# A change to a kernel

A Trainium2 kernel in raw Bass. Each change is traced through the code before it is run; then its result is given, and at the end why.

## The inputs

From the reference program:

~~~python
kernel_name = 'mk_perceiver_d1_seqx_r2_4b3488'
~~~

The reference program's inputs, by name, type and shape:

~~~text
x: float32 [32, 64, 512]
ctx_1024: float32 [32, 1601, 512]
L0_xattn_w_sim: float32 [1536]
L0_xattn_b_sim: float32 [1]
L0_xattn_W_qv: float32 [2048, 512]
L0_xattn_b_qv: float32 [512]
L0_attn_Wq: float32 [512, 512]
L0_attn_bq: float32 [512]
L0_attn_Wk: float32 [512, 512]
L0_attn_bk: float32 [512]
L0_attn_Wv: float32 [512, 512]
L0_attn_bv: float32 [512]
L0_attn_Wm: float32 [512, 512]
L0_attn_bm: float32 [512]
L0_ffn_w_router: float32 [8, 512]
L0_ffn_w1_stack: float32 [8, 512, 512]
L0_ffn_w2_stack: float32 [8, 512, 512]
L0_ffn_ws1: float32 [1024, 512]
L0_ffn_ws2: float32 [512, 1024]
~~~

## The kernel

This version passes the check below. Parts that the changes do not touch are left out, as marked.

~~~python
from contextlib import ExitStack
import concourse.bass as bass
from concourse import mybir
F32 = mybir.dt.float32
I32 = mybir.dt.int32
U32 = mybir.dt.uint32
F32R = mybir.dt.float32r
ALU = mybir.AluOpType
ACT = mybir.ActivationFunctionType
AX = mybir.AxisListType.X
P = 128
B, S, D = 32, 64, 512
J = 1601
T = B * S // P
KD = D // P
# ... lines 16 to 24 left out
FS = 1024
KF = FS // P
E, F = 8, 512
GT = (2 * B * S) // P + E - 1
# ... lines 29 to 34 stand in the diff
EPS = 1e-5
SCALE = float(HD) ** 0.5
MASKED = -1.0e12
BIG = 3.0e38
def perceiver_layer(nc, x, ctx_n, ctx_t, w1, w23, b_sim, w_qv, b_qv, wq, wk, wv, wm, b_qk, bv, bm,
# ... lines 40 to 43 left out
    with ExitStack() as stack:
        def sb(name, shape, dt=F32):
            return stack.enter_context(nc.sbuf_tensor(name, shape, dt))
        def sem(name):
            return stack.enter_context(nc.semaphore(name))
# ... lines 49 to 54 left out
        row_a = sb("row_a", [P, D])
        row_b = sb("row_b", [P, D])
        w23c = sb("w23c", [P, 2, KD])
        bqkc = sb("bqkc", [P, 2, KD])
        bsim = sb("bsim", [P, 1])
# ... lines 60 to 78 left out
        ARENA = 42528
        SPLIT = 21 * KD * P * 2
        with nc.sbuf_tensor("arena", [P, ARENA + T * D], F32) as arena:
            pass
        with nc.sbuf_tensor("raw_weights", [P, 4, KD, D], F32) as raw_weights:
# ... lines 84 to 87 left out
        with nc.sbuf_tensor("raw_ws2", [P, KF, D], F32) as raw_ws2:
            pass
        split_ws2 = sb("split_ws2", [P, 2, KF, D], F32R)
        sb("arena_rest", [P, ARENA + T * D - WS - 2 * KF * D])
        X = arena[:, ARENA:].rearrange("p (t d) -> p t d", d=D)
        used = [0]
        def at(lo):
            used[0] = lo
# ... lines 96 to 114 left out
        w_qv_sb = carve(4 * KD, D)
# ... lines 116 to 118 left out
        hc = carve(D)
        hc2 = carve(D)
# ... lines 121 to 152 left out
        ws2_sb = carve(KF, D)
        ws2_p = split_ws2[:, 1], split_ws2[:, 0]
# ... lines 155 to 157 left out
        raw_ws1 = raw_weights[:, 0:2].rearrange("p a k d -> p (a k d)").rearrange("p (k n) -> p k n", n=FS)
        ws1_lo = as_split(carve(KD, FS))
        at(4 * KD * D + 2 * D)
        ws1_hi = as_split(carve(KD, FS))
        ws1_p = ws1_hi, ws1_lo
        shT_p = [as_split(carve(KF, 2 * P)) for _ in range(2)]
        h2T_p = [as_split(carve(KD, 2 * P)) for _ in range(2)]
        relu = [row_a[:, :], row_b[:, :]]
# ... lines 166 to 194 left out
        inter = row_a[:, :]
        h2_l = row_b[:, :]
        h2T_l = [xgT, interT]
        shT_l = [arena[:, lo:lo + KF * P].rearrange("p (k n) -> p k n", n=P)
                 for lo in (6 * KD * D, 6 * KD * D + 3 * D)]
        assert KF * P == 2 * D
# ... lines 201 to 207 left out
        def group_bank(p, g):
            return bank(5 if isinstance(p, int) and p == 0 and g == 2 else 1 + g)
# ... lines 210 to 216 stand in the diff
        rows_in = sem("rows_in")
        w1_in, w2_in, wr_in = (sem(n) for n in ("w1_in", "w2_in", "wr_in"))
        pool_step, consts_ready = sem("pool_step"), sem("consts_ready")
        pool_go = sem("pool_go")
        dve_step = sem("dve_step")
        stats_ready = sem("stats_ready")
        var_ready, std_ready, ln_ready = sem("var_ready"), sem("std_ready"), sem("ln_ready")
        hc_ready, c_ready, hc2_ready, xb_ready = (
            sem(n) for n in ("hc_ready", "c_ready", "hc2_ready", "xb_ready"))
# ... lines 226 to 253 left out
        ws1_split, ws2_split, wsl_in = sem("ws1_split"), sem("ws2_split"), sem("wsl_in")
        ws1_in, ws2_in = sem("ws1_in"), sem("ws2_in")
# ... lines 256 to 269 left out
        x_v = x.rearrange("(t p) d -> p t d", p=P)
        out_v = out.rearrange("(t p) d -> p t d", p=P)
        block = stack.enter_context(nc.Block())
# ... lines 273 to 283 stand in the diff
                        src = ctx_t[bass.ds(2 * t + h, 1), k].rearrange("o p n -> p (o n)")
                        sp.dma_start(ctxT[h][:, k, :], src).then_inc(ctxT_in[k], 16)
            def load_ctx_N(t, first):
                for q in range(NP):
                    if not first:
                        sp.wait_ge(pv_done, NP * t + (q + 1 - NP))
                    for h in range(2):
                        one = ctx_n[bass.ds(2 * t + h, 1)].rearrange("o j d -> (o j) d")
                        if q < NP - 1:
                            n = JM // (NP - 1)
                            main = one[0:JM * P].rearrange("(p c) d -> p c d", c=JM)
                            sp.dma_start(ctxN[h][:, n * q:n * (q + 1), :],
# ... lines 296 to 307 stand in the diff
                    sp.dma_start(X[:, TX:TY, :], x_v[:, TX:TY, :]).then_inc(x_in[0], 16)
# ... lines 309 to 314 stand in the diff
            sp.wait_ge(sim_done, KD * (T))
            for dst, src in zip(w_raw, (wq, wk, wv, wm)):
                sp.dma_start(dst, src.rearrange("(k p) n -> p k n", p=P)).then_inc(attnw_in, 16)
            sp.wait_ge(c_ready, T)
            sp.dma_start(row_a[:, :], bv.partition_broadcast(P)).then_inc(rows_in, 16)
            sp.wait_ge(xb_ready, T)
            sp.dma_start(row_b[:, :], bm.partition_broadcast(P)).then_inc(rows_in, 16)
            sp.wait_ge(feats_done, T)
            sp.dma_start(raw_ws2[:, :, :], ws2t.rearrange("(k p) n -> p k n", p=P)).then_inc(ws2_in, 16)
# ... lines 324 to 331 left out
            sp.dma_start(raw_ws1, ws1t.rearrange("(k p) n -> p k n", p=P)).then_inc(ws1_in, 16)
# ... lines 333 to 337 left out
            for i in range(2):
                r = slice(TH // 2 * i, TH // 2 * (i + 1))
                sp.wait_ge(x3_ready, TH // 2 * (i + 1))
                sp.dma_start(away[:, r, :], X[:, r, :]).then_inc(x3_out[i], 16)
# ... lines 342 to 371 left out
            for lo, hi, dst, src in ((1, 1 + KD, ws1_sb, ws1t), (1 + KD, 1 + KD + KF, ws2_sb, ws2t)):
                with sp.Fori(lo, hi) as n:
                    for i in range(2):
                        slots(2 * n + i, i)
                    k = bass.ds(n - lo, 1)
                    sp.dma_start(dst[:, k, :], src.rearrange("(k p) n -> p k n", p=P)[:, k, :]).then_inc(wsl_in, 16)
            with sp.Fori(1 + KD + KF, GP - 1) as n:
# ... lines 379 to 383 left out
            sp.dma_start(X[:, 0:TH, :], x3_away.rearrange("(t p) d -> p t d", p=P)).then_inc(x3_back, 16)
            with sp.Fori(0, T - 2) as t:
                sp.wait_ge(mix_ready, t + 1)
                sp.dma_start(out_v[:, bass.ds(t, 1), :], X[:, bass.ds(t, 1), :]).then_inc(out_sem, 16)
            for t in (T - 2, T - 1):
                sp.wait_ge(mix_ready, t + 1)
                sp.wait_ge(x3_ready, t + 1)
                sp.dma_start(out_v[:, t:t + 1, :], X[:, t:t + 1, :]).then_inc(out_sem, 16)
            sp.wait_ge(out_sem, 16 * T)
        @block.gpsimd
        def _(pool):
# ... lines 395 to 407 left out
                                    base=-S, pattern=[[-1, S]], channel_multiplier=1).then_inc(consts_ready, 1)
            def copies(t, first):
# ... lines 410 to 419 stand in the diff
            pool.wait_ge(pv_done, NP * (T))
            for i in range(2):
                nc.gpsimd.memset(Kbd[i], 0.0).then_inc(kbd_zero, 1)
            pool.wait_ge(feats_done, T)
# ... lines 424 to 445 stand in the diff
            nc.gpsimd.iota(iota_k, pattern=[[P, T]], base=0, channel_multiplier=0,
# ... lines 447 to 449 left out
            with pool.Fori(0, T // 2) as n:
                for i in range(2):
# ... lines 452 to 454 left out
                    pool.sem_inc(pool_go, 1)
# ... lines 456 to 461 left out
            def gather(n, i, first):
                if not first:
                    pool.wait_ge(mix_ready, 4 * (n - 1) + i + 1)
                    pool.sem_inc(pool_go, 1)
# ... lines 466 to 468 left out
                pool.sem_inc(pool_go, 1)
# ... lines 470 to 475 left out
            with pool.Fori(1, T // 4) as n:
# ... lines 477 to 479 left out
        def _(act):
            def copy(o, i):
                return nc.scalar.activation(o, i, ACT.Copy)
            def sqrt_of_var(s, lo=0, hi=T):
                act.wait_ge(var_ready, s + 1)
                nc.scalar.activation(var[:, lo:hi], var[:, lo:hi], ACT.Sqrt).then_inc(std_ready, 1)
# ... lines 486 to 492 left out
            def normed_copy(t, i, first=False):
                act.wait_ge(qT_ready, KD * (t + 1))
# ... lines 495 to 508 stand in the diff
                for h in range(2):
                    r = slice(S * h, S * (h + 1))
                    nc.scalar.activation(bexp[r, :],
# ... lines 512 to 533 stand in the diff
            stage_a(T - 2, 0)
            stage_a(T - 1, 1, more=False)
# ... lines 536 to 542 stand in the diff
            def h1_high(t, i, n):
                act.wait_ge(h1T_done, t + 1)
                if n is not None:
# ... lines 546 to 554 left out
            def keys(t, i, n, first):
# ... lines 556 to 558 left out
                for h in range(HG):
                    r = slice(HD * h, HD * (h + 1))
# ... lines 561 to 575 left out
            def stage_b(n, now, last, first=False, second=False, more=True):
                a = 2 * n
                if last:
                    pt_copy(a - 2, second)
                    exp_probs(a - 1, False)
                    attn_high(a - 2, 0, second)
                    pt_copy(a - 1, False)
                if now:
# ... lines 584 to 590 stand in the diff
                    h1_high(a + 2, 0, n + 1)
# ... lines 592 to 596 left out
            for i in range(1, 4):
# ... lines 598 to 604 stand in the diff
            def router(t, i, first, source=None):
# ... lines 606 to 609 left out
            stage_b(T // 2 - 1, True, True, more=False)
# ... lines 611 to 638 left out
            def shared(p, more=True):
                relu_of(p, 0)
                relu_of(p, 1)
                if more:
# ... lines 643 to 650 left out
            with act.Fori(3, TR // 2 - 1) as n:
                for i in range(2):
                    router(2 * n + i, i, False)
            for i in range(2):
# ... lines 655 to 661 stand in the diff
            relu_of(0, 2)
# ... lines 663 to 665 left out
            for t in range(TR, T):
# ... lines 667 to 673 left out
            with act.Fori(1, TA // 2 - 1) as p:
                shared(p)
            shared(TA // 2 - 1, more=False)
# ... lines 677 to 686 left out
            with act.Fori(1, GT) as g:
# ... lines 688 to 708 left out
        def _(dve):
# ... lines 710 to 715 left out
            def finish_norm(s, count, lo=0, hi=T):
                r = slice(lo, hi)
                dve.wait_ge(stats_ready, count)
                step(v.tensor_tensor(mean[:, r], stats[:, r, 1], stats[:, r, 4], ALU.add))
                step(v.tensor_scalar(mean[:, r], mean[:, r], 0.5, None, ALU.mult))
                step(v.tensor_tensor(dmean[:, r], stats[:, r, 1], stats[:, r, 4], ALU.subtract))
                step(v.tensor_tensor(dmean[:, r], dmean[:, r], dmean[:, r], ALU.mult))
                step(v.tensor_tensor(var[:, r], stats[:, r, 2], stats[:, r, 5], ALU.add))
                step(v.scalar_tensor_tensor(var[:, r], dmean[:, r], D / 4.0, var[:, r], ALU.mult, ALU.add))
                v.tensor_scalar(var[:, r], var[:, r], 1.0 / D, EPS, ALU.mult, ALU.add).then_inc(var_ready, 1)
                dve.wait_ge(std_ready, s + 1)
                step(v.reciprocal(rstd[:, r], var[:, r]))
                v.scalar_tensor_tensor(nmr[:, r], mean[:, r], -1.0, rstd[:, r], ALU.mult, ALU.mult
                                       ).then_inc(ln_ready, 1)
                dve.wait_ge(ln_ready, s + 1)
            def x_tile(t):
                return X[:, bass.ds(t, 1), :].rearrange("p o d -> p (o d)")
            def normed(o, t):
# ... lines 734 to 743 stand in the diff
                r = slice(S * h, S * (h + 1))
                step(v.memset(same_batch[r, r], 1.0))
            step(v.tensor_copy(causal[S:P, :], causal_b[S:P, :]))
            def norm_a(t, first):
                if not first:
# ... lines 749 to 754 stand in the diff
            def queries(t, first):
                dve.wait_ge(hcT_done, t + 1)
                if not first:
                    dve.wait_ge(sim_done, KD * (t))
                for k in range(KD):
                    v.tensor_scalar(qT[:, k, :], bank(4)[:, P * k:P * (k + 1)], w23c[:, 1, k:k + 1],
                                    w23c[:, 0, k:k + 1], ALU.mult, ALU.add).then_inc(qT_ready, 1)
            def maxima(t, first):
                dve.wait_ge(sim_done, KD * (t + 1))
                if not first:
                    dve.wait_ge(exp_done, t)
                    dve.wait_ge(bexp_ready, 3 * t)
                    dve.wait_ge(mxb_done, t)
                v.reduce_max(smax, ps[:, 0:4, :].rearrange("p a b -> p (a b)")[:, 0:J], AX).then_inc(max_ready, 1)
                dve.wait_ge(max_ready, t + 1)
                v.tensor_scalar(nsmax, smax, -1.0, None, ALU.mult).then_inc(nmax_ready, 1)
                dve.wait_ge(c_ready, t + 1)
                v.scalar_tensor_tensor(smx, smax, cdot, bsim[:, :], ALU.add, ALU.add).then_inc(smx_ready, 1)
                dve.wait_ge(smx_ready, t + 1)
                v.tensor_scalar(diag, ident[:, :], smx, None, ALU.mult).then_inc(diag_ready, 1)
            def batch_max(t, first):
                dve.wait_ge(mxb_done, t + 1)
                if not first:
                    dve.wait_ge(bexp_ready, 3 * t)
                for h in range(2):
                    r = slice(S * h, S * (h + 1))
                    v.reduce_max(bmax[r, :], bank(6)[r, S * h:S * (h + 1)], AX).then_inc(bmax_ready, 1)
                dve.wait_ge(bmax_ready, 2 * (t + 1))
                v.tensor_scalar(nbmax, bmax, -1.0, None, ALU.mult).then_inc(nbmax_ready, 1)
            def batch_weights(t, first):
                dve.wait_ge(bexp_ready, 3 * (t + 1))
                if not first:
                    dve.wait_ge(hb_done, t)
                v.reciprocal(brec, bsum).then_inc(brec_ready, 1)
                dve.wait_ge(brec_ready, t + 1)
                v.tensor_scalar(bmat, same_batch[:, :], ecol, brec, ALU.mult, ALU.mult).then_inc(bmat_ready, 1)
            def exp_copies(t, first):
                for g in (1, 3):
                    dve.wait_ge(et_done, 4 * t + g + 1)
                    if not first and g == 1:
                        dve.wait_ge(pv_done, NP * (t))
                    if g == 1:
                        v.tensor_copy(ET[:, 4:8, :].rearrange("p a b -> p (a b)"), bank(1)).then_inc(et_dve, 1)
                    else:
                        v.tensor_copy(ET[0:JT, JM, :], bank(3)[0:JT, 0:P]).then_inc(et_dve, 1)
            def attended(t, first):
                dve.wait_ge(exp_done, t + 1)
                v.reciprocal(rs, erow).then_inc(rs_ready, 1)
                dve.wait_ge(pv_done, NP * (t + 1))
                dve.wait_ge(rs_ready, t + 1)
                if not first:
                    dve.wait_ge(hqT_done, t)
                v.tensor_scalar(hq, bank(7), rs, None, ALU.mult).then_inc(hq_ready, 1)
            def features(t, i):
                dve.wait_ge(hb_done, t + 1)
                v.tensor_copy(hbar[:, :, :], bank(6).rearrange("p (k b s) -> p k b s", k=KD, b=2)[:, :, :, 0]
                              ).then_inc(hbar_ready, 1)
                dve.wait_ge(F1_ready, t + 1)
# ... lines 813 to 826 stand in the diff
            def other_chunks(t):
                for k in range(1, KD):
                    combined(t, k)
            def residual_a(t):
                dve.wait_ge(feats_done, t + 1)
                dve.wait_ge(xb_ready, t + 1)
# ... lines 833 to 844 stand in the diff
                    queries(t + 1, False)
                batch_weights(t, False)
                other_chunks(t - 1)
                residual_a(t - 1)
                if more:
# ... lines 850 to 877 stand in the diff
            stage_a(T - 2, 0)
            stage_a(T - 1, 1, more=False)
# ... lines 880 to 883 left out
            def low_part(o, src, high):
                return v.tensor_tensor(o, src.rearrange("p (k n) -> p k n", n=P), high.bitcast(F32), ALU.subtract)
            def h1_low(t, i):
                dve.wait_ge(h1hi_ready, t + 1)
                c = slice(P * i, P * (i + 1))
# ... lines 889 to 895 left out
                                       bqkc[:, row, 2 * j:2 * j + 2].unsqueeze(2).to_broadcast([P, 2, w]), ALU.add)
# ... lines 897 to 903 stand in the diff
            features(T - 1, (T - 1) % 2)
            combined(T - 1, 0)
            low_weights(0)
            other_chunks(T - 1)
            for i in range(2):
# ... lines 909 to 915 stand in the diff
                if not first:
# ... lines 917 to 923 left out
            def values(t, i, first):
# ... lines 925 to 927 left out
                for b in range(2):
                    rb = slice(S * b, S * (b + 1))
                    for e in range(2):
                        src = bank(3)[rb].rearrange("p (g e d) -> p g e d", e=2, d=HD)[:, :, e, :]
                        bias = row_a[rb].rearrange("p (g e d) -> p g e d", e=2, d=HD)[:, :, e, :]
                        v.tensor_tensor(Vbd[i][S * e:S * (e + 1), b, :, HD * e:HD * (e + 1)], src, bias,
                                        ALU.add).then_inc(vbd_ready, 1)
            def masked_scores(t, first):
# ... lines 936 to 944 left out
                v.tensor_tensor(sm, sm, rmax[:, :].unsqueeze(2).to_broadcast([P, H, S]), ALU.subtract
# ... lines 946 to 958 left out
            def residual_b(t):
# ... lines 960 to 963 left out
                row_stats(t).then_inc(stats_ready, 1)
            def stage_b(n, now, last, first=False, second=False, more=True):
# ... lines 966 to 976 left out
                if last:
                    attended_b(a - 2, second)
# ... lines 979 to 985 left out
                if second:
# ... lines 987 to 989 left out
                if more:
# ... lines 991 to 997 stand in the diff
                    attn_low(a - 1, 1)
# ... lines 999 to 1002 left out
                if more:
# ... lines 1004 to 1018 left out
            def norm_c(t, i, first=False):
                if not first:
# ... lines 1021 to 1027 stand in the diff
            stage_b(T // 2 - 1, True, True, more=False)
            masked_scores(T - 1, False)
# ... lines 1030 to 1048 left out
            for i in range(2):
                router(TR - 2 + i, i, False)
            assert TR == 12
# ... lines 1052 to 1056 left out
            def h2_low(p, i):
                dve.wait_ge(h2hi_ready, 2 * p + i + 1)
                c = slice(P * i, P * (i + 1))
# ... lines 1060 to 1063 left out
            def shared_low(p, g):
                dve.wait_ge(shhi_ready, 4 * p + g + 1)
                part = slice(2 * g, 2 * g + 2)
                dve.wait_ge(sq_ready, 4 * p + g + 1)
                v.tensor_tensor(shT_p[1][:, part, :].rearrange("p a b -> p (a b)"), relu[g % 2],
                                shT_p[0][:, part, :].rearrange("p a b -> p (a b)").bitcast(F32), ALU.subtract
                                ).then_inc(shlo_ready, 1)
            def residual_c(t, i):
                dve.wait_ge(shared_done, t + 1)
                v.tensor_tensor(x_tile(t), x_tile(t), bank(5 + i), ALU.add).then_inc(x3_ready, 1)
# ... lines 1074 to 1080 stand in the diff
            for i in range(2):
                norm_c(2 + i, i)
# ... lines 1083 to 1089 left out
            for i in range(2):
                router(TR + 2 + i, i, False)
# ... lines 1092 to 1099 left out
            def shared(p, more=True, norms=True, scatter=None):
                shared_start(p, more, norms)
                if scatter is not None:
                    scattered_norm(scatter)
                shared_rest(p)
                if scatter is not None:
                    scattered_norm(scatter + 1)
            def shared_start(p, more=True, norms=True):
                square(p, 0)
                square(p, 1)
                if more:
                    for i in range(2):
                        h2_low(p + 1, i)
                if norms:
# ... lines 1114 to 1133 left out
            v.tensor_tensor(pr2, lg[:, :, :], over_e(v0), ALU.subtract).then_inc(rexp_in, 1)
# ... lines 1135 to 1138 left out
            for probs, val, arg, onehot in ((pr, v0, e0, oh0), (pr2, v1, e1, oh1)):
                if probs is pr2:
# ... lines 1141 to 1171 left out
            while d < E:
                step(v.tensor_copy(b[:, 0:d], a[:, 0:d]))
                step(v.tensor_tensor(b[:, d:E], a[:, d:E], a[:, 0:E - d], ALU.add))
                a, b, d = b, (st1 if b is st0 else st0), 2 * d
            ends, first_tile = a, b
            step(v.tensor_tensor(first_tile, ends, nt, ALU.subtract))
            step(v.tensor_tensor(slotm, slotm, src, ALU.add))
            step(v.tensor_tensor(slotm, slotm, tot, ALU.subtract))
# ... lines 1180 to 1189 left out
            def scattered_norm(n):
                for i in range(2):
                    t = 2 * n + i
                    if not (isinstance(n, int) and n == 0):
# ... lines 1194 to 1200 left out
            with dve.Fori(2, 4) as p:
                shared(p, scatter=2 * p - 2)
            shared(4, norms=False, scatter=6)
            shared_start(TA // 2 - 1, more=False, norms=False)
# ... lines 1205 to 1209 left out
            def experts(g, i, now, last, following=None):
                if following is not None:
# ... lines 1212 to 1224 left out
            with dve.Fori(1, GP - 1) as n:
# ... lines 1226 to 1274 left out
        def _(pe):
# ... lines 1276 to 1285 left out
            def normed_T(t, first):
                pe.wait_ge(hc_ready, t + 1)
                if not first:
                    pe.wait_ge(F1_ready, t)
                transposes(bank(4), hc).then_inc(hcT_done, 1)
            def batch_means(t):
                pe.wait_ge(bmat_ready, t + 1)
                pe.wait_ge(hc2_ready, t + 1)
# ... lines 1294 to 1305 stand in the diff
                    pe.wait_ge(et_dve, 2 * t)
                for k in range(KD):
                    pe.wait_ge(ctxT_in[k], 32 * (t + 1))
                    for n, (at_j, w) in enumerate(JB):
                        for h in range(2):
# ... lines 1311 to 1319 stand in the diff
                pe.wait_ge(F3_ready, t + 1)
                for k in range(KD):
                    mm(bank(5), F3[:, k, :], w_qv_sb[:, 2 * KD + k, :], start=False, stop=False)
            def combined_chunk(t, i, k):
                if k == 0:
                    pe.wait_ge(F1_ready, t + 1)
                pe.wait_ge(wc_ready, 2 * (KD * t + k + 1))
                for h in range(2):
                    r = slice(S * h, S * (h + 1))
                    last = mm(bank(5)[r, :], F1[i][:, k, r], Wc[:, h, :], start=False, stop=(k == KD - 1))
                if k < KD - 1:
                    last.then_inc(wc_used, 1)
                else:
                    last.then_inc(feats_done, 1)
            def spread_max(t, first=False):
                pe.wait_ge(diag_ready, t + 1)
                if not first:
                    pe.wait_ge(hbar_ready, t)
                mm(bank(6)[:, 0:P], ones[:, :], diag, start=True, stop=True).then_inc(mxb_done, 1)
            def exp_T(t):
                pe.wait_ge(exp_done, t + 1)
                for c in range(JC):
                    w = P if c < JM else JT
                    last = nc.tensor.transpose(bank(c // 4)[0:w, P * (c % 4):P * (c % 4 + 1)],
# ... lines 1344 to 1350 stand in the diff
                    w = P if c < JM else JT
                    if c == 0:
# ... lines 1353 to 1361 left out
                    for h in range(2):
                        last = mm(bank(7)[S * h:S * (h + 1), :], ET[0:w, c, S * h:S * (h + 1)], ctxN[h][0:w, c, :],
# ... lines 1364 to 1379 stand in the diff
                    normed_T(t + 1, False)
                attend(t, i)
                if more:
                    similarities(t + 1, False)
            normed_T(0, True)
# ... lines 1385 to 1395 stand in the diff
            stage_a(T - 1, 1, more=False)
            attended_T(T - 1, False)
            batch_means(T - 1)
            for i in range(2):
                normed_T_b(i, i)
            features(T - 1)
            for k in range(KD):
                combined_chunk(T - 1, 1, k)
            PASSES = ((0, 0), (0, 1), (1, 0))
            def split_rows(dst, lhs, rhs, arrived=None):
                n = lhs[0].shape[1]
                for k in range(n):
                    if arrived is not None:
                        arrived(k)
                    for i, (a, b) in enumerate(PASSES):
                        last = mm(dst, lhs[a][:, k, :], rhs[b][:, k, :],
                                  start=(k + i == 0), stop=(k == n - 1 and i == 2))
                return last
            def project(dst, w, j, tokens):
                for m in range(2):
                    c = slice(P * (2 * j + m), P * (2 * j + m + 1))
# ... lines 1417 to 1439 left out
            def project_out(t, i):
                pe.wait_ge(ahi_ready, t + 1)
                pe.wait_ge(alo_ready, t + 1)
                split_rows(bank(7), attnT[i], wm_p).then_inc(out_done, 1)
# ... lines 1444 to 1450 left out
            def project_v(i):
                split_rows(bank(3), [p[:, :, P * i:P * (i + 1)] for p in h1T], wv_p).then_inc(v_done, 1)
            def stage_b(n, now, last, first=False, second=False, more=True):
# ... lines 1454 to 1460 left out
                if last:
                    pe.wait_ge(p_ready, a - 1)
                    if not second:
# ... lines 1464 to 1492 left out
                if last:
# ... lines 1494 to 1496 left out
                    if second:
# ... lines 1498 to 1519 left out
            stage_b(1, True, True, second=True)
            with pe.Fori(2, T // 2 - 1) as n:
                stage_b(n, True, True)
            stage_b(T // 2 - 1, True, True, more=False)
# ... lines 1524 to 1582 left out
            for i in range(2):
                router_T(TR - 2 + i, i, False)
                router(TR - 3 + i, 1 - i)
            router(TR - 1, 1)
            def shared_first(p, first=False, second=False):
                pe.wait_ge(h2hi_ready, 2 * (p + 1))
                pe.wait_ge(h2lo_ready, 2 * (p + 1))
                for g in range(KF // 2):
                    if not first:
                        pe.wait_ge(relu_ready, 4 * p + g - 3)
                    if (first or second) and g == 2:
                        pe.wait_ge(lg_read, 3 if second else 2)
                    project(group_bank(p, g), ws1_p, g, h2T_p).then_inc(sh_done, 1)
            def shared_second(p, i, first=False):
# ... lines 1597 to 1601 left out
                split_rows(bank(5 + i), [a[:, :, P * i:P * (i + 1)] for a in shT_p], ws2_p,
                           arrived if i == 0 else None).then_inc(shared_done, 1)
            def shared(p, second=False, more=True):
                shared_first(p)
                for i in range(2):
                    if more:
# ... lines 1608 to 1614 stand in the diff
            for t in range(TR, T):
                if t == TR + 1:
                    pe.wait_ge(relu_ready, 1)
                router_T(t, t % 2, False, late_bank[t % 2])
                if t == TR + 1:
                    pe.wait_ge(relu_ready, 3)
                if t > TR:
                    router(t - 1, 1 - t % 2)
            router(T - 1, 1)
            shared_first(1, second=True)
            pe.wait_ge(msk_ready, 1)
            flat = msk.rearrange("p a b -> p (a b)")
            mm(bank(6)[:, 0:T * E], earlier[:, :], flat, start=True, stop=True)
# ... lines 1628 to 1634 stand in the diff
            shared_second(0, 1, first=True)
            with pe.Fori(2, TA // 2 - 1) as p:
                shared(p)
            shared(TA // 2 - 1, more=False)
            def expert(g):
                return pe.value_load(eg_i[0:1, bass.ds(g, 1)], min_val=0, max_val=E - 1)
            def experts(g, now, last, second=False, between=None):
                if last:
                    pe.wait_ge(inter_ready, g)
                    if not second:
# ... lines 1645 to 1653 left out
                if between is not None:
                    between()
                if last:
                    e = expert(g - 1)
                    if second:
                        pe.wait_ge(w2_in, 96)
                    pe.wait_ge(iT_ready, g)
                    if not second:
# ... lines 1662 to 1673 left out
            experts(1, True, True, second=True)
            with pe.Fori(2, GT - 1) as g:
# ... lines 1676 to 1694 left out
            def first_of_last():
                pe.wait_ge(wsl_in, 16 * (KD + KF))
# ... lines 1697 to 1699 left out
            experts(GT - 1, True, True, between=lambda: last_T(0))
            experts(GT, False, True, between=first_of_last)
# ... lines 1702 to 1712 left out
def kernel(x, ctx_1024, L0_xattn_w_sim, L0_xattn_b_sim, L0_xattn_W_qv, L0_xattn_b_qv, L0_attn_Wq, L0_attn_bq,
# ... lines 1714 to 1726 left out
    ins = {
# ... lines 1728 to 1730 left out
        "w1": w_sim[0:D],
        "w23": np.stack([cols(w_sim[D:2 * D]), cols(w_sim[2 * D:])], axis=1),
        "b_sim": np.asarray(L0_xattn_b_sim),
        "w_qv": np.asarray(L0_xattn_W_qv),
# ... lines 1735 to 1752 left out
~~~

## The check

Each version is built for the chip and then run in the instruction-level simulator with its race detector on. The run must end, and the outputs must be finite and agree with the reference within bounds. A version can fail by a data race, a semaphore race, a deadlock, NaN or inf, wrong values, a read of memory that it has not written, or a refusal by the build. The simulator fills memory that was never written with NaN and refuses most reads of bytes that still belong to an earlier tile. The race detector takes semaphore waits and drains, with what follows from them, as order. Queue order serves between TensorE's matmuls and transposes, except in the row-tile case below; on another engine it does not order a compute instruction's write after an earlier compute instruction's read, whatever the distance. It also counts as data races, when nothing orders them, two engines on one PSUM bank and 32-partition quadrant, reads included; two matmuls from different row tiles of one tiling mode into one bank and quadrant; and two Pool instructions in which different Q7 cores both read or both write the same 16 partitions, the cores being counted from each operand's start partition. A wait on an engine's compute instruction covers its earlier compute instructions. Most reads of SBUF or PSUM bytes last written under another tensor's name are refused, padding included.

## Change 1, to the kernel above

~~~diff
--- before.py
+++ after.py
@@ -29,6 +29,7 @@
 GP = GT // 2
 TR = T - 4
 TX = 7
+TW = 3
 TY = (TX + T) // 2
 TA = 3 * T // 4
 TH = T // 2
@@ -210,7 +211,7 @@
         def logits(g):
             return bank(3 + 2 * (g % 2))
         x_in = [sem(f"x_in{i}") for i in range(2)]
-        const_in, wqv_in = sem("const_in"), sem("wqv_in")
+        x_early, const_in, wqv_in, wqv_ends_in = (sem(n) for n in ("x_early", "const_in", "wqv_in", "wqv_ends_in"))
         ctxT_in = [sem(f"ctxT_in{k}") for k in range(KD)]
         ctxN_in = [sem(f"ctxN_in{q}") for q in range(NP)]
         attnw_in = sem("attnw_in")
@@ -273,11 +274,9 @@
         @block.sync
         def _(sp):
             sp.dma_start(X[:, 0:1, :], x_v[:, 0:1, :]).then_inc(x_in[0], 16)
-            sp.dma_start(w23c[:, :, :], w23).then_inc(const_in, 16)
-            sp.dma_start(bsim[:, :], b_sim.partition_broadcast(P)).then_inc(const_in, 16)
-            sp.dma_start(row_a[:, :], w1.partition_broadcast(P)).then_inc(const_in, 16)
-            def load_ctx_T(t, first):
-                for k in range(KD):
+            sp.dma_start(w23c[:, :, :], w23).then_inc(x_in[0], 16)
+            def load_ctx_T(t, first, lo=0, hi=KD):
+                for k in range(lo, hi):
                     if not first:
                         sp.wait_ge(sim_done, KD * t + (k + 1 - KD))
                     for h in range(2):
@@ -296,12 +295,18 @@
                                          main[:, n * q:n * (q + 1), :]).then_inc(ctxN_in[q], 16)
                         else:
                             sp.dma_start(ctxN[h][0:JT, JM, :], one[JM * P:J]).then_inc(ctxN_in[q], 16)
-            load_ctx_T(0, True)
-            sp.dma_start(X[:, 1:TX, :], x_v[:, 1:TX, :]).then_inc(rows_in, 16)
+            load_ctx_T(0, True, 0, 1)
+            sp.dma_start(bsim[:, :], b_sim.partition_broadcast(P)).then_inc(const_in, 16)
+            sp.dma_start(row_a[:, :], w1.partition_broadcast(P)).then_inc(const_in, 16)
+            load_ctx_T(0, True, 1, KD)
+            sp.dma_start(X[:, 1:TW, :], x_v[:, 1:TW, :]).then_inc(x_early, 16)
+            load_ctx_N(0, True)
             sp.dma_start(row_b[:, :], b_qv.partition_broadcast(P)).then_inc(rows_in, 16)
             sp.dma_start(bqkc[:, :, :], b_qk).then_inc(rows_in, 16)
-            load_ctx_N(0, True)
-            sp.dma_start(w_qv_sb, w_qv.rearrange("(k p) n -> p k n", p=P)).then_inc(wqv_in, 16)
+            w_qv_v = w_qv.rearrange("(k p) n -> p k n", p=P)
+            sp.dma_start(w_qv_sb[:, KD:3 * KD, :], w_qv_v[:, KD:3 * KD, :]).then_inc(wqv_in, 16)
+            sp.dma_start(w_qv_sb[:, 0:KD, :], w_qv_v[:, 0:KD, :]).then_inc(wqv_ends_in, 16)
+            sp.dma_start(w_qv_sb[:, 3 * KD:4 * KD, :], w_qv_v[:, 3 * KD:4 * KD, :]).then_inc(wqv_ends_in, 16)
             for t in range(1, TX - 1):
                 load_ctx_T(t, False)
                 if t == TX - 3:
@@ -309,6 +314,8 @@
                 if t == TX - 2:
                     sp.dma_start(X[:, TY:T, :], x_v[:, TY:T, :]).then_inc(x_in[1], 16)
                 load_ctx_N(t, False)
+                if t == 1:
+                    sp.dma_start(X[:, TW:TX, :], x_v[:, TW:TX, :]).then_inc(x_early, 16)
             with sp.Fori(TX - 1, T) as t:
                 load_ctx_T(t, False)
                 load_ctx_N(t, False)
@@ -410,10 +417,12 @@
                 pool.wait_ge(hc_ready, t + 1)
                 if not first:
                     pool.wait_ge(hb_done, t)
+                pool.sem_inc(pool_go, 1)
+                nc.gpsimd.tensor_copy(hc2, hc).then_inc(hc2_ready, 1)
+                if first:
+                    pool.wait_ge(rows_in, 32)
                 xt = X[:, bass.ds(t, 1), :].rearrange("p o d -> p (o d)")
                 nc.gpsimd.tensor_tensor(xt, xt, row_b[:, :], ALU.add).then_inc(xb_ready, 1)
-                nc.gpsimd.tensor_copy(hc2, hc).then_inc(hc2_ready, 1)
-            pool.wait_ge(rows_in, 48)
             copies(0, True)
             with pool.Fori(1, T) as t:
                 copies(t, False)
@@ -424,22 +433,29 @@
             for i in range(2):
                 nc.gpsimd.memset(Vbd[i], 0.0).then_inc(vbd_zero, 1)
             nc.gpsimd.memset(zero, 0.0).then_inc(zero_ready, 1)
-            pool.wait_ge(rows_in, 80)
+            pool.wait_ge(rows_in, 64)
             def add_bm(t):
                 pool.wait_ge(h1_ready, t + 1)
                 xt = X[:, bass.ds(t, 1), :].rearrange("p o d -> p (o d)")
                 nc.gpsimd.tensor_tensor(xt, xt, row_b[:, :], ALU.add).then_inc(xb2_ready, 1)
-            def split_weights(lo, hi, raw, loaded, done):
-                pool.wait_ge(loaded, 16)
-                nc.gpsimd.tensor_copy(hi, raw).then_inc(done, 1)
-                pool.wait_ge(done, 1)
-                nc.gpsimd.tensor_tensor(lo, raw, hi.bitcast(F32), ALU.subtract).then_inc(done, 1)
+            def split_rows(lo, hi, raw, k, done):
+                one = slice(k, k + 1)
+                nc.gpsimd.tensor_copy(hi[:, one, :], raw[:, one, :]).then_inc(done, 1)
+                pool.wait_ge(done, 2 * k + 1)
+                nc.gpsimd.tensor_tensor(lo[:, one, :], raw[:, one, :], hi[:, one, :].bitcast(F32), ALU.subtract
+                                        ).then_inc(done, 1)
             with pool.Fori(0, T // 4) as t:
                 add_bm(t)
-            split_weights(ws2_p[1], ws2_p[0], raw_ws2[:, :, :], ws2_in, ws2_split)
-            with pool.Fori(T // 4, T) as t:
+            pool.wait_ge(ws2_in, 16)
+            for t in range(T // 4, T // 4 + KF):
+                split_rows(ws2_p[1], ws2_p[0], raw_ws2, t - T // 4, ws2_split)
                 add_bm(t)
-            split_weights(ws1_lo, ws1_hi, raw_ws1, ws1_in, ws1_split)
+            with pool.Fori(T // 4 + KF, T) as t:
+                add_bm(t)
+            pool.wait_ge(ws1_in, 16)
+            halves = [w.rearrange("p k (a n) -> p (k a) n", a=2) for w in (ws1_lo, ws1_hi, raw_ws1)]
+            for k in range(2 * KD):
+                split_rows(*halves, k, ws1_split)
             pool.wait_ge(out_done, T)
             nc.gpsimd.iota(iota_m8, pattern=[[1, E]], base=-E, channel_multiplier=0,
                            allow_small_or_imprecise_dtypes=True).then_inc(iota_ready, 1)
@@ -495,14 +511,12 @@
                 if not first:
                     act.wait_ge(feats_done, t - 1)
                 copy(F1[i].rearrange("p a b -> p (a b)"), bank(4)).then_inc(F1_ready, 1)
-            def after_scores(t, i, first=False, more=True):
+            def after_scores(t, i, first=False, more=True, norms=None):
                 for g in (0, 2):
                     act.wait_ge(et_done, 4 * t + g + 1)
                     if not first and g == 0:
                         act.wait_ge(pv_done, NP * (t))
                     copy(ET[:, 4 * g:4 * g + 4, :].rearrange("p a b -> p (a b)"), bank(g)).then_inc(et_act, 1)
-                if first:
-                    sqrt_of_var(1, 1, TX)
                 act.wait_ge(nbmax_ready, t + 1)
                 if not first:
                     act.wait_ge(bmat_ready, t)
@@ -512,22 +526,26 @@
                                          bank(6)[r, S * h:S * (h + 1)], ACT.Exp, bias=nbmax[r, :],
                                          accum_out=bsum[r, :]).then_inc(bexp_ready, 1)
                 nc.scalar.activation(ecol, smx, ACT.Exp, bias=nbmax).then_inc(bexp_ready, 1)
+                if norms is not None:
+                    sqrt_of_var(*norms)
                 if more:
                     normed_copy(t + 1, 1 - i, first)
             def attended_copy(t):
                 act.wait_ge(hqT_done, t + 1)
                 copy(F2.rearrange("p a b -> p (a b)"), bank(5)).then_inc(F2_ready, 1)
-            def stage_a(t, i, more=True):
+            def stage_a(t, i, more=True, norms=None):
                 attended_copy(t - 1)
                 exp_scores(t, False)
-                after_scores(t, i, more=more)
+                after_scores(t, i, more=more, norms=norms)
             sqrt_of_var(0, 0, 1)
             normed_copy(0, 0, True)
             exp_scores(0, True)
-            after_scores(0, 0, first=True)
-            for t in range(1, TX - 1):
+            after_scores(0, 0, first=True, norms=(1, 1, TW))
+            stage_a(1, 1)
+            stage_a(2, 0, norms=(2, TW, TX))
+            for t in range(3, TX - 1):
                 stage_a(t, t % 2)
-            sqrt_of_var(2, TX, T)
+            sqrt_of_var(3, TX, T)
             with act.Fori((TX - 1) // 2, T // 2 - 1) as n:
                 for i in range(2):
                     stage_a(2 * n + i, i)
@@ -536,7 +554,7 @@
             def round_weights(i):
                 act.wait_ge(attnw_in, 64)
                 nc.scalar.activation(w_hi[i], w_raw[i], ACT.Copy).then_inc(w_hi_ready, 1)
-            sqrt_of_var(3, 0, T - 1)
+            sqrt_of_var(4, 0, T - 1)
             attended_copy(T - 1)
             round_weights(0)
             act.wait_ge(pv_done, NP * T)
@@ -584,7 +602,7 @@
                     keys(a, 0, n, first)
                     keys(a + 1, 1, n, first)
                 if now and not more:
-                    sqrt_of_var(5, 0, TR)
+                    sqrt_of_var(6, 0, TR)
                 if last:
                     attn_high(a - 1, 1, second)
                 if more:
@@ -598,7 +616,7 @@
                 round_weights(i)
             act.wait_ge(kbd_zero, 2)
             stage_b(0, True, False, first=True)
-            sqrt_of_var(4, T - 1, T)
+            sqrt_of_var(5, T - 1, T)
             stage_b(1, True, True, second=True)
             with act.Fori(2, T // 2 - 1) as n:
                 stage_b(n, True, True)
@@ -655,7 +673,7 @@
                 h2_high(0, i, True)
             for i in range(2):
                 router(TR - 2 + i, i, False)
-            sqrt_of_var(6, TR, T)
+            sqrt_of_var(7, TR, T)
             relu_of(0, 0, True)
             relu_of(0, 1, True)
             shared_high(0, 0, True)
@@ -734,10 +752,9 @@
                 return v.tensor_scalar(o, x_tile(t), rstd[:, bass.ds(t, 1)], nmr[:, bass.ds(t, 1)], ALU.mult, ALU.add)
             def row_stats(t):
                 return v.bn_stats(stats[:, bass.ds(t, 1), :].rearrange("p o s -> p (o s)"), x_tile(t))
-            dve.wait_ge(x_in[0], 16)
+            dve.wait_ge(x_in[0], 32)
             row_stats(0).then_inc(stats_ready, 1)
             finish_norm(0, 1, 0, 1)
-            dve.wait_ge(const_in, 48)
             dve.wait_ge(consts_ready, 5)
             step(v.memset(same_batch[:, :], 0.0))
             for h in range(2):
@@ -749,6 +766,9 @@
                     dve.wait_ge(hcT_done, t)
                     dve.wait_ge(hc2_ready, t)
                 normed(hc, t).then_inc(hc_ready, 1)
+                if not first:
+                    row_dot(t)
+            def row_dot(t):
                 dve.wait_ge(hc_ready, t + 1)
                 v.scalar_tensor_tensor(Wc[:, 0, :], hc, 1.0, row_a[:, :], ALU.mult, ALU.mult,
                                        accum_out=cdot).then_inc(c_ready, 1)
@@ -813,14 +833,14 @@
                 dve.wait_ge(F2_ready, t + 1)
                 v.tensor_tensor(F3.rearrange("p a b -> p (a b)"), F1[i].rearrange("p a b -> p (a b)"),
                                 F2.rearrange("p a b -> p (a b)"), ALU.mult).then_inc(F3_ready, 1)
-            def combined(t, k, first=False):
+            def combined(t, k, first=False, ahead=2):
                 if k > 0:
                     dve.wait_ge(wc_used, (KD - 1) * t + k)
                 else:
                     dve.wait_ge(hbar_ready, t + 1)
-                    dve.wait_ge(c_ready, min(t + 3, T) if isinstance(t, int) else t + 3)
+                    dve.wait_ge(c_ready, min(t + ahead + 1, T) if isinstance(t, int) else t + ahead + 1)
                 if first:
-                    dve.wait_ge(wqv_in, 16)
+                    dve.wait_ge(wqv_ends_in, 32)
                 for h in range(2):
                     v.scalar_tensor_tensor(Wc[:, h, :], w_qv_sb[:, 3 * KD + k, :], hbar[:, k, h:h + 1],
                                            w_qv_sb[:, k, :], ALU.mult, ALU.add).then_inc(wc_ready, 1)
@@ -833,12 +853,17 @@
                 v.tensor_tensor(x_tile(t), x_tile(t), bank(5), ALU.add).then_inc(x1_ready, 1)
                 dve.wait_ge(x1_ready, t + 1)
                 row_stats(t).then_inc(stats_ready, 1)
-            def stage_a(t, i, second=False, more=True):
+            def early_features(t, i, first=False):
+                features(t, i)
+                combined(t, 0, first, ahead=1)
+                other_chunks(t)
+                residual_a(t)
+            def stage_a(t, i, more=True):
                 maxima(t, False)
                 features(t - 1, 1 - i)
                 if more:
                     norm_a(t + 1, False)
-                combined(t - 1, 0, second)
+                combined(t - 1, 0)
                 batch_max(t, False)
                 exp_copies(t, False)
                 if more:
@@ -850,28 +875,49 @@
                     attended(t, False)
             norm_a(0, True)
             queries(0, True)
+            dve.wait_ge(const_in, 32)
+            row_dot(0)
             maxima(0, True)
-            dve.wait_ge(rows_in, 48)
-            for t in range(1, TX):
+            dve.wait_ge(x_early, 16)
+            for t in range(1, TW):
                 row_stats(t).then_inc(stats_ready, 1)
             batch_max(0, True)
             exp_copies(0, True)
-            finish_norm(1, TX, 1, TX)
+            batch_weights(0, True)
+            finish_norm(1, TW, 1, TW)
             norm_a(1, False)
             queries(1, False)
-            batch_weights(0, True)
             attended(0, True)
-            stage_a(1, 1, second=True)
-            for t in range(2, TX - 2):
+            early_features(0, 0, first=True)
+            maxima(1, False)
+            norm_a(2, False)
+            batch_max(1, False)
+            exp_copies(1, False)
+            queries(2, False)
+            batch_weights(1, False)
+            attended(1, False)
+            early_features(1, 1)
+            maxima(2, False)
+            batch_max(2, False)
+            exp_copies(2, False)
+            batch_weights(2, False)
+            dve.wait_ge(x_early, 32)
+            for t in range(TW, TX):
+                row_stats(t).then_inc(stats_ready, 1)
+            finish_norm(2, TX + 2, TW, TX)
+            norm_a(3, False)
+            queries(3, False)
+            attended(2, False)
+            for t in range(3, TX - 2):
                 stage_a(t, t % 2)
-            dve.wait_ge(x_in[0], 32)
+            dve.wait_ge(x_in[0], 48)
             with dve.Fori(TX, TY) as t:
                 row_stats(t).then_inc(stats_ready, 1)
             stage_a(TX - 2, (TX - 2) % 2)
             dve.wait_ge(x_in[1], 16)
             with dve.Fori(TY, T) as t:
                 row_stats(t).then_inc(stats_ready, 1)
-            finish_norm(2, T + TX - 2, TX, T)
+            finish_norm(3, T + TX - 2, TX, T)
             with dve.Fori((TX - 1) // 2, T // 2 - 1) as n:
                 for i in range(2):
                     stage_a(2 * n + i, i)
@@ -897,7 +943,7 @@
             def low_weights(i):
                 dve.wait_ge(w_hi_ready, i + 1)
                 v.tensor_tensor(w_lo[i], w_raw[i], w_hi[i].bitcast(F32), ALU.subtract).then_inc(w_lo_ready, 1)
-            finish_norm(3, 2 * T - 1, 0, T - 1)
+            finish_norm(4, 2 * T - 1, 0, T - 1)
             for i in range(2):
                 norm_b(i, i, True)
             attended(T - 1, False)
@@ -909,7 +955,7 @@
                 h1_low(i, i)
             low_weights(1)
             residual_a(T - 1)
-            dve.wait_ge(rows_in, 80)
+            dve.wait_ge(rows_in, 64)
             dve.wait_ge(vbd_zero, 2)
             def queries_b(n, j, first):
                 dve.wait_ge(q_done, 2 * n + j + 1)
@@ -991,7 +1037,7 @@
                     norm_b(a + 2, 0)
                     norm_b(a + 3, 1)
                 elif now:
-                    finish_norm(5, 2 * T + TR, 0, TR)
+                    finish_norm(6, 2 * T + TR, 0, TR)
                 if now:
                     values(a, 0, first)
                 if last:
@@ -1021,7 +1067,7 @@
                     dve.wait_ge(h2T_done, t - 1)
                 normed(h2[i], t).then_inc(h2_ready, 1)
             stage_b(0, True, False, first=True)
-            finish_norm(4, 2 * T, T - 1, T)
+            finish_norm(5, 2 * T, T - 1, T)
             stage_b(1, True, True, second=True)
             with dve.Fori(2, T // 2 - 1) as n:
                 stage_b(n, True, True)
@@ -1074,7 +1120,7 @@
             copy_logits(1)
             for i in range(2):
                 h2_low(0, i)
-            finish_norm(6, 3 * T, TR, T)
+            finish_norm(7, 3 * T, TR, T)
             for i in range(2):
                 router(TR + i, i, False)
             copy_logits(2)
@@ -1294,12 +1340,12 @@
                 for k in range(KD):
                     last = mm(bank(6)[:, P * k:P * (k + 1)], hc2[:, P * k:P * (k + 1)], bmat, start=True, stop=True)
                 last.then_inc(hb_done, 1)
-            def attended_T(t, first):
+            def attended_T(t, first=False):
                 pe.wait_ge(hq_ready, t + 1)
                 if not first:
                     pe.wait_ge(x1_ready, t)
                 transposes(bank(5), hq).then_inc(hqT_done, 1)
-            def similarities(t, first):
+            def similarities(t, first, between=None):
                 pe.wait_ge(qT_ready, KD * (t + 1))
                 if not first:
                     pe.wait_ge(et_act, 2 * t)
@@ -1311,9 +1357,11 @@
                             last = mm(bank(n)[S * h:S * (h + 1), 0:w], qT[:, k, S * h:S * (h + 1)],
                                       ctxT[h][:, k, at_j:at_j + w], start=(k == 0), stop=(k == KD - 1))
                     last.then_inc(sim_done, 1)
-            def features(t, second=False):
+                    if between is not None:
+                        between(k)
+            def features(t, first=False):
                 pe.wait_ge(F2_ready, t + 1)
-                if second:
+                if first:
                     pe.wait_ge(wqv_in, 16)
                 for k in range(KD):
                     mm(bank(5), F2[:, k, :], w_qv_sb[:, KD + k, :], start=(k == 0), stop=False)
@@ -1344,7 +1392,7 @@
                                                expS[:, P * c:P * c + w], ident[:, :])
                     if c % 4 == 3 or c == JC - 1:
                         last.then_inc(et_done, 1)
-            def attend(t, i, first=False):
+            def attend(t, i, first=False, alone=False):
                 if not first:
                     pe.wait_ge(hq_ready, t)
                 for c in range(JC):
@@ -1364,16 +1412,21 @@
                                   start=(c == 0), stop=(c == JC - 1))
                     if c % 3 == 2 or c == JC - 1:
                         last.then_inc(pv_done, 1)
-                    if c % 3 == 2 and not first:
+                    if c % 3 == 2 and not alone:
                         combined_chunk(t - 1, 1 - i, c // 3)
             pe.wait_ge(consts_ready, 5)
             def normed_T_b(t, i):
                 pe.wait_ge(h1_ready, t + 1)
                 transposes(bank(i), h1[i]).then_inc(h1T_done, 1)
-            def stage_a(t, i, second=False, more=True):
-                attended_T(t - 1, second)
+            def early_features(t, first=False):
+                attended_T(t, first)
+                batch_means(t)
+                features(t, first)
+                similarities(t + 1, False, between=lambda k: combined_chunk(t, t % 2, k))
+            def stage_a(t, i, more=True):
+                attended_T(t - 1)
                 batch_means(t - 1)
-                features(t - 1, second)
+                features(t - 1)
                 spread_max(t)
                 exp_T(t)
                 if more:
@@ -1385,11 +1438,21 @@
             similarities(0, True)
             spread_max(0, first=True)
             exp_T(0)
-            attend(0, 0, first=True)
+            attend(0, 0, first=True, alone=True)
             normed_T(1, False)
-            similarities(1, False)
-            stage_a(1, 1, second=True)
-            with pe.Fori(1, T // 2 - 1) as n:
+            early_features(0, first=True)
+            spread_max(1)
+            exp_T(1)
+            normed_T(2, False)
+            attend(1, 1, alone=True)
+            early_features(1)
+            spread_max(2)
+            exp_T(2)
+            attend(2, 0, alone=True)
+            normed_T(3, False)
+            similarities(3, False)
+            stage_a(3, 1)
+            with pe.Fori(2, T // 2 - 1) as n:
                 for i in range(2):
                     stage_a(2 * n + i, i)
             stage_a(T - 2, 0)
@@ -1608,7 +1671,7 @@
                         tokens_T_c(p + 1, i)
                 for i in range(2):
                     shared_second(p - 1, i, second)
-            pe.wait_ge(ws1_split, 2)
+            pe.wait_ge(ws1_split, 4 * KD)
             shared_first(0, first=True)
             for i in range(2):
                 tokens_T_c(1, i)
@@ -1628,7 +1691,7 @@
             mm(bank(6)[:, T * E:2 * T * E], ones[:, :], flat, start=True, stop=True).then_inc(prefix_done, 1)
             for i in range(2):
                 tokens_T_c(2, i)
-            pe.wait_ge(ws2_split, 2)
+            pe.wait_ge(ws2_split, 2 * KF)
             pe.wait_ge(lg_read, T // KD)
             shared_second(0, 0, first=True)
             pe.wait_ge(prefix_read, 2)
~~~

### Trace

1. The diff in order.
 - Semaphores: new constant `TW = 3`; new `x_early`, `wqv_ends_in`.
 - SP: `w23c` moves to `x_in[0]`; `const_in` keeps two loads. Rows 1..2 and 3..6 of X go to `x_early`, so `rows_in` loses one load. `w_qv_sb` comes in three pieces.
 - Pool: `hc2` is copied before the X add, with a `pool_go` increment; `rows_in` waits are 32 and 64. Both weight splits go slice by slice.
 - ACT: the square roots move and are renumbered 0..7.
 - DVE: `row_dot` leaves `norm_a`; `early_features` serves tokens 0 and 1; `combined` takes `ahead`; `finish_norm` is renumbered.
 - PE: `early_features`, `between`, `alone`; waits of `4 * KD` and `2 * KF` on the splits.

2. Constants: T=16, KD=4, KF=8, TX=7, TY=11. On `x_in[0]`, X0 and w23c reach 32, the DVE's first wait. The third load is issued at t=4, behind `sim_done` waits that need `qT_ready`, which follows that wait. It cannot meet it early, and the later wait is 48. `const_in` reaches 32 before `row_dot(0)` reads `row_a` and `maxima(0)` reads `bsim`. `w23c` is covered by `x_in[0]`.

3. Can the second `x_early` load help meet the wait for 16? It follows `load_ctx_N(1)`, whose last wait is `pv_done` NP*1. That needs `attend(0)`, which consumes DVE's `exp_copies(0)`, and DVE passed `x_early` 16 before it. The two loads are ordered, and 32 later means both landed.

4. `rows_in`: b_qv and bqkc give 32; bv and bm give 64. bv is issued after `c_ready` T, and each `norm_a(t)` needs `hc2_ready` t. From t=2 that is a Pool copy behind the 32 wait, so no late increment can meet it. DVE no longer waits 48, but it reads `bqkc` after 64.

5. Pool order: `hc2_ready` no longer covers the X add. The waits on the X add are in `residual_a`, at `xb_ready` t+1, and before SP's bm load into `row_b`, at `xb_ready` T. `hc2` overwrite waits `hb_done` t; `hc` overwrite waits `hcT_done` t and `hc2_ready` t. Each is closed by its own wait.

6. `w_qv_sb`: PE reads KD+k and 2KD+k, inside KD:3KD, after `wqv_in` 16. DVE reads k and 3KD+k after `wqv_ends_in` 32. All four quarters are loaded once.

7. Token 0 across engines. DVE: `batch_weights(0)` (bexp 3) precedes `finish_norm(1)`; ACT does bexp first and then `sqrt_of_var(1, 1, 3)`, the same order. `norm_a(1)`, `queries(1)` give qT 8. PE does `attend(0)`, `normed_T(1)`, then `attended_T(0)` (hq 1), `batch_means(0)` (bmat 1, hc2 1) and `features(0)` (F2 1, from ACT after `normed_copy(1)` with qT 8). DVE `combined(0, 0)` asks hbar 1 and c_ready 2; row dots 0 and 1 are done. PE `similarities(1)` asks ctxT[k] 64, which SP issues after sim_done k+1, already 4. Chunk k follows `sim_done`, and DVE's next Wc waits `wc_used` k. No cycle appears.

8. Could `row_dot(2)` overwrite Wc[:, 0] while PE still reads chunk 3 of token 0? It follows `residual_a(0)`, which waited `feats_done` 1. `row_dot(3)` follows `residual_a(1)` with feats 2. `cdot` is overwritten by `row_dot(2)` after `maxima(1)` waited `smx_ready` 2, and `maxima(2)` runs before `row_dot(3)`, so each token reads its own value.

9. Token 1: `norm_a(2)` wants hc2 2; Pool wants hb 1, present. PE: `spread_max(1)` (hbar 1), `exp_T(1)`, `normed_T(2)` (F1 2), `attend(1)` (hq 1). DVE `queries(2)` after `exp_copies(1)`, `batch_weights(1)` with bexp 6, `attended(1)`. ACT `normed_copy(2)` wants qT 12 and feats 1 before overwriting F1[0]. PE `attended_T(1)` wants x1 1, so bank 5 has been read. `early_features(1, 1)` uses F1[1], and PE uses `t % 2` = 1. `combined(1, 0)` wants c_ready 3: three dots. `wc_used` 3+k matches three increments per token.

10. Token 2: DVE reaches `batch_weights(2)` with bexp 9, then x_early 32, then `finish_norm(2)`; ACT's root follows bexp 9. `norm_a(3)` wants hc2 3, from hb 2. PE's `attend(2)` precedes `normed_T(3)`; it needs nothing from `norm_a(3)`. `stage_a(3)` then wants sim 16, hb 3, F2 3: `attended_copy(2)` follows `normed_copy(3)` with qT 16, feats 2. `combined(2, 0)` wants c_ready 5 after `norm_a(4)`. Loops meet: PE 3, then 4..13; DVE 3, 4, 5, then 6..13; ACT 3, 4, 5, then 6..13; then 14 and 15.

11. `stats_ready`: 1; rows 1, 2 give 3 = TW. Residuals 0 and 1 give 5, rows 3..6 give 9 = TX+2. Residuals 2, 3, 4 and nine rows give 21 = T+TX-2. Later counts 31, 32, 44, 48 are unchanged. The roots are numbered 0..7 in the same order in ACT and DVE.

12. Banks: bank 6 is written by `spread_max` only after hbar, and by `batch_means` after bmat. Banks 0..3 are rewritten by `similarities` after both ET counts. Bank 5 stays open during `similarities`, which clears bits only in banks 0..3; the Trainium skill's PSUM page confines a first matmul's clear to its own bank. Contractions span all partitions, so there is no row tile pair.

13. Splits: slice k raises `done` to 2k+1 and then 2k+2. ws2 ends at 16 = 2*KF; ws1 with eight half rows ends at 16 = 4*KD. Argument order stays lo, hi, raw. The rearrange `p k (a n) -> p (k a) n` merges contiguous dims. Trips 4..11 then 12..15 cover `add_bm`. Even if `ws1_lo` lay over its raw slice, hi was waited for first. Whether an omitted SP line waits on these counts cannot be seen.

14. Forecast: the riskiest new access is DVE's early reuse of Wc between `row_dot` and `combined`, closed by the `feats_done` wait in `residual_a` and the `c_ready` count with `ahead=1`. No printed line leads to a fault; what remains is in left-out lines. The version is expected to pass.

Verdict before the run: it passes the check (chance of passing: 86 in 100).

### Result

The version passed the check. It also gave the right result on a Trainium2 chip.

## Why change 1 passed

A near version deadlocked:

~~~text
DeadlockException: Deadlock detected!
simulate(): machine quiescent with 40 timeline(s) still parked — deadlock:
  core 0 I-1099: parked on SemWait { wait: SyncWait { sync_type: semaphore, id: 125, ant_name: Some("var_ready"), wait_mode: sem_ge_imm, wait_value: Some(3), wait_reg: None }, receive_overhead_ns: 8 }
  core 0 I-136: parked on SemWait { wait: SyncWait { sync_type: semaphore, id: 135, ant_name: Some("sim_done"), wait_mode: sem_ge_imm, wait_value: Some(9), wait_reg: None }, receive_overhead_ns: 0 }
[cut]
~~~

From that version to this one (the hunks that bear on the fault; one other is left out):

~~~diff
--- before.py
+++ after.py
@@ -527,6 +527,6 @@
                                          accum_out=bsum[r, :]).then_inc(bexp_ready, 1)
                 nc.scalar.activation(ecol, smx, ACT.Exp, bias=nbmax).then_inc(bexp_ready, 1)
-                if first:
-                    sqrt_of_var(1, 1, TW)
+                if norms is not None:
+                    sqrt_of_var(*norms)
                 if more:
                     normed_copy(t + 1, 1 - i, first)
@@ -534,15 +534,15 @@
                 act.wait_ge(hqT_done, t + 1)
                 copy(F2.rearrange("p a b -> p (a b)"), bank(5)).then_inc(F2_ready, 1)
-            def stage_a(t, i, more=True):
+            def stage_a(t, i, more=True, norms=None):
                 attended_copy(t - 1)
                 exp_scores(t, False)
-                after_scores(t, i, more=more)
+                after_scores(t, i, more=more, norms=norms)
             sqrt_of_var(0, 0, 1)
             normed_copy(0, 0, True)
             exp_scores(0, True)
-            after_scores(0, 0, first=True)
+            after_scores(0, 0, first=True, norms=(1, 1, TW))
             stage_a(1, 1)
-            sqrt_of_var(2, TW, TX)
-            for t in range(2, TX - 1):
+            stage_a(2, 0, norms=(2, TW, TX))
+            for t in range(3, TX - 1):
                 stage_a(t, t % 2)
             sqrt_of_var(3, TX, T)
@@ -898,14 +898,14 @@
             attended(1, False)
             early_features(1, 1)
+            maxima(2, False)
+            batch_max(2, False)
+            exp_copies(2, False)
+            batch_weights(2, False)
             dve.wait_ge(x_early, 32)
             for t in range(TW, TX):
                 row_stats(t).then_inc(stats_ready, 1)
-            maxima(2, False)
             finish_norm(2, TX + 2, TW, TX)
             norm_a(3, False)
-            batch_max(2, False)
-            exp_copies(2, False)
             queries(3, False)
-            batch_weights(2, False)
             attended(2, False)
             for t in range(3, TX - 2):
~~~

The place most likely to break was the third norm handshake. DVE's `finish_norm(2, TX + 2, TW, TX)` raises `var_ready` to 3 and then waits `std_ready` 3; ACT's root waits `var_ready` 3.

The near version put `sqrt_of_var(2, TW, TX)` after `stage_a(1, 1)` and before ACT's token 2 stage. That stage opens with `attended_copy(1)`, which raises `F2_ready` to 2. DVE needs that value in `early_features(1, 1)`, ahead of `finish_norm(2, ...)`. ACT waited on DVE and DVE on ACT. The message names I-1099 parked on `var_ready` 3. PE's `features(1)` needs the same count before `similarities(2)`, so `sim_done` stayed at 8 and SP's first load for token 3 parked on `sim_done` 9. DVE's park is in the cut part, so that half comes from the code.

In this version `norms=(2, TW, TX)` puts the root inside token 2's `after_scores`, after `attended_copy(1)` and the third `bexp_ready`. DVE matches it: `maxima(2, False)` through `batch_weights(2, False)` now precede the finish. Moving only ACT's root would, by the code, deadlock again, because ACT needs `nbmax_ready` 3 from `batch_max(2, False)` (not run).

The rule comes from the code: each engine runs in order, so both sides must place the handshake consistently with their other waits. The check and the chip run passed.

The trace in hindsight. The forecast was right. Step 10 decided it with "ACT's root follows bexp 9", but neither it nor step 9 traced `F2_ready` 2, the count that broke the near version; step 14 ranked the `Wc` reuse as riskier.

Step 12 is false in "Contractions span all partitions": `attend` contracts over `ET[0:w, ...]`, and the last chunk has 1601 - 12 * 128 = 65 rows. It still starts at partition 0.

Step 3's link from `attend(0)` to `exp_copies(0)` rests on left-out waits. Step 13's "Even if `ws1_lo` lay over its raw slice" is a guess about left-out addresses and does not treat overlap with another slice. The pass settles both doubts for the checker.

To carry over. When a norm handshake between two in-order engines is moved in a pipelined prologue, list on each engine what precedes its half, and check that neither half stands before an increment the other engine needs to reach its own half.
